# A change to a kernel

A Trainium2 kernel in raw Bass. Each change is traced through the code before it is run; then its result is given, and at the end why.

## The inputs

From the reference program:

~~~python
kernel_name = 'mk_seq_preln_d1_jaxref_r4_332231'
_drawn_inputs = setup_inputs
def setup_inputs(seed: int=0):
    np.random.seed(seed)
    _w = jnp.asarray
    def _L0_attn_setup():
        import jax, jax.numpy as jnp
        import numpy as np
        B, S, QD = (2, 1024, 512)
        H, D = (32, 64)
        INNER = H * D
        key = jax.random.key(seed)
        ks = jax.random.split(key, 6)
        scale = 1.0 / np.sqrt(QD)
        return {'hidden_states': jax.random.normal(ks[0], (B, S, QD), dtype=jnp.float32), 'Wq': jax.random.normal(ks[1], (QD, INNER), dtype=jnp.float32) * scale, 'Wk': jax.random.normal(ks[2], (QD, INNER), dtype=jnp.float32) * scale, 'Wv': jax.random.normal(ks[3], (QD, INNER), dtype=jnp.float32) * scale, 'Wo': jax.random.normal(ks[4], (INNER, QD), dtype=jnp.float32) * (1.0 / np.sqrt(INNER)), 'bo': jax.random.normal(ks[5], (QD,), dtype=jnp.float32) * 0.01}
    _L0_attn_in = _L0_attn_setup()
    def _L0_ffn_setup():
        import jax, jax.numpy as jnp
        import numpy as np
        E, TOP_K, D, H = (8, 2, 512, 352)
        B, S = (2, 512)
        key = jax.random.key(seed)
        ks = jax.random.split(key, 8)
        x = jax.random.normal(ks[0], (B, S, D), dtype=jnp.float32)
        gate_w = jax.random.normal(ks[1], (E, D), dtype=jnp.float32) * (1.0 / np.sqrt(D))
        gate_b = jax.random.normal(ks[2], (E,), dtype=jnp.float32) * 0.01
        bias = jnp.zeros((E,), dtype=jnp.float32)
        w1 = jax.random.normal(ks[3], (E, H, D), dtype=jnp.float32) * (1.0 / np.sqrt(D))
        b1 = jax.random.normal(ks[4], (E, H), dtype=jnp.float32) * 0.01
        w2 = jax.random.normal(ks[5], (E, D, H), dtype=jnp.float32) * (1.0 / np.sqrt(H))
        b2 = jax.random.normal(ks[6], (E, D), dtype=jnp.float32) * 0.01
        return {'x': x, 'gate_w': gate_w, 'gate_b': gate_b, 'bias': bias, 'w1': w1, 'b1': b1, 'w2': w2, 'b2': b2}
    _L0_ffn_in = _L0_ffn_setup()
    _d = {'L0_attn_hidden_states': _L0_attn_in['hidden_states'], 'L0_attn_Wq': _L0_attn_in['Wq'], 'L0_attn_Wk': _L0_attn_in['Wk'], 'L0_attn_Wv': _L0_attn_in['Wv'], 'L0_attn_Wo': _L0_attn_in['Wo'], 'L0_attn_bo': _L0_attn_in['bo'], 'L0_ffn_gate_w': _L0_ffn_in['gate_w'], 'L0_ffn_gate_b': _L0_ffn_in['gate_b'], 'L0_ffn_bias': _L0_ffn_in['bias'], 'L0_ffn_w1': _L0_ffn_in['w1'], 'L0_ffn_b1': _L0_ffn_in['b1'], 'L0_ffn_w2': _L0_ffn_in['w2'], 'L0_ffn_b2': _L0_ffn_in['b2']}
    _x0 = _d['L0_attn_hidden_states']
    _d['L0_attn_hidden_states'] = jax.random.normal(jax.random.fold_in(jax.random.key(seed), 1), (1, 2048, 512), dtype=_x0.dtype)
    del _x0
    return _d
def setup_inputs(seed=0):
    import zlib
    import numpy as np
    out = dict(_drawn_inputs(seed))
    spreads = {'L0_ffn_bias': (0.0, 0.1)}
    factors = {'L0_ffn_b1': 8.0, 'L0_ffn_b2': 8.0}
    for name, (base, spread) in spreads.items():
        noise = np.random.default_rng([zlib.crc32(name.encode()), seed]).standard_normal(out[name].shape)
        drawn = base * np.exp(spread * noise) if base else spread * noise
        out[name] = jnp.asarray(drawn.astype(out[name].dtype))
    for name, factor in factors.items():
        out[name] = (out[name] * factor).astype(out[name].dtype)
    return out
~~~

## The kernel

This version passes the check below. Parts that the changes do not touch are left out, as marked.

~~~python
from contextlib import ExitStack
import concourse.bass as bass
from concourse import mybir
F32 = mybir.dt.float32
F32R = mybir.dt.float32r
BF16 = mybir.dt.bfloat16
F16 = mybir.dt.float16
I32 = mybir.dt.int32
U16 = mybir.dt.uint16
U32 = mybir.dt.uint32
ALU = mybir.AluOpType
ACT = mybir.ActivationFunctionType
AX_X = mybir.AxisListType.X
ds = bass.ds
P = 128
T = 2048
D = 512
INNER = 2048
HD = 64
NT = T // P
FB = D // P
CW = 512
# ... lines 23 to 27 left out
H = 352
EH = E * H
HB = 3
HR = H - 2 * P
W1T = EH // P
NS = T * 2 // P + E - 1
TW = NS + 1
# ... lines 35 to 40 left out
KB = 1024
BASE = 16512
def block_kernel(nc, x, Wq, Wk, Wv, Wo, bo, gate_w, gate_b, gbias, w1, b1, w2, b2, out):
    xnT_dram = nc.dram_tensor("xnT_dram", (NT, P, D), F32, kind="Internal").ap()
    xr_dram = nc.dram_tensor("xr_dram", (ZEROED * P, 2 * D), U16, kind="Internal").ap()
    meta_dram = nc.dram_tensor("meta_dram", (MROWS * P, 2), F32, kind="Internal").ap()
    meta_rows = meta_dram.rearrange("(r p) v -> r (p v)", p=P)
    def sb(name, cols, at, dt=F32, parts=P):
        assert at + (2 if dt in (BF16, F16, U16) else 4) * cols <= 229344 - BASE, name
        return nc.alloc_sbuf_tensor_at(name, [parts, cols], dt, offset=BASE + at)
# ... lines 51 to 88 left out
    xp = sb("xp", 2 * D, 178 * KB, U16)
    xp_last = sb("xp_last", 2 * D, 180 * KB, U16)
# ... lines 91 to 93 left out
    M0 = 200 * KB
    ident = sb("ident", P, M0)
    ones = sb("ones", P, M0 + 512, F32R)
    neg_ident = sb("neg_ident", P, M0 + 512, F32R)
    bd_hi = sb("bd_hi", P, M0 + 1024, F32R)
    bd_lo = sb("bd_lo", P, M0 + 2048, F32R)
    bo_b = sb("bo_b", D, M0 + 3072)
    scores = sb("scores", E, M0 + 5120)
    top8 = sb("top8", E, M0 + 5152)
    topi8 = sb("topi8", E, M0 + 5184, U32)
    gb_b = sb("gb_b", E, M0 + 5760)
    gb2_b = sb("gb2_b", E, M0 + 5792)
    b1_in = sb("b1_in", H, 172 * KB, parts=E)
    gw_in = sb("gw_in", D, 174 * KB, parts=E)
    gwT = sb("gwT", FB * E, M0 + 5216)
    nrec = sb("nrec", 2 * HC, M0 + 5344)
    scores_pe = sb("scores_pe", E, M0 + 5408)
    xn2T = sb("xn2T", D, 201 * KB)
    b2_in = sb("b2_in", P, 174 * KB - 512, parts=FB * E)
    eps = sb("eps", 1, M0 + 5824)
    warm = sb("warm", 1, M0 + 5632)
    st6 = sb("st6", 6, M0 + 5856)
    mv = sb("mv", 2, M0 + 5888)
    rs = sb("rs", 5, M0 + 5920)
    nrm = sb("nrm", 3 * HC, M0 + 5952)
    top = sb("top", NT * E, M0 + 6048)
    topi = sb("topi", NT * E, M0 + 6560, U32)
    slot_token = sb("slot_token", TW, M0 + 7072, I32)
    slot_gate = sb("slot_gate", TW, M0 + 7232)
    tile_expert = sb("tile_expert", TW, M0 + 7392, I32)
    b1T = sb("b1T", HB * E, M0 + 7552)
    b2T = sb("b2T", FB * E, M0 + 7712)
    zero = sb("zero", D, 198 * KB)
    zero16 = sb("zero16", D, 198 * KB + 512, U16)
    w1_hi = sb("w1_hi", FB * EH, 0, F32R)
    w1_lo = sb("w1_lo", FB * EH, 44 * KB, F32R)
    w2_hi = sb("w2_hi", E * HB * D, 88 * KB, F32R)
    w2_lo = sb("w2_lo", E * HB * D, 136 * KB, F32R)
    w1_at = [(n * KB) for n in (152, 154, 156, 158, 190, 192, *range(104, 122, 2), 134, 136, 194, 182, 184, 186, 188)]
    w1_in = [sb(f"w1_in{k}", D, w1_at[k]) for k in range(W1T)]
    W2C = H + 1
    W2M = 156 * KB - 192
    w2_at = [122 * KB, 122 * KB + 5664, W2M + 5664, W2M, W2M + 2 * 5664, W2M + 3 * 5664,
# ... lines 137 to 143 stand in the diff
        at_ = used[0]
        used[0] += -(-(2 if dt is BF16 else 4) * cols // 32) * 32
        assert used[0] <= R2 + 4 * KB
        return sb(name, cols, at_, dt)
    iota_e = small_sb("iota_e", E)
    iota_j = small_sb("iota_j", TW)
    k128 = small_sb("k128", NT)
# ... lines 151 to 154 left out
    before = small_sb("before", P, BF16)
# ... lines 156 to 158 left out
    hot = [small_sb(f"hot{b}", 2 * E) for b in range(2)]
    idx2 = [small_sb(f"idx2{b}", 2) for b in range(2)]
    slot8 = [small_sb(f"slot8{b}", E) for b in range(2)]
    prod = small_sb("prod", 2 * E)
    slot_i = [small_sb(f"slot_i{b}", 2, I32) for b in range(2)]
    vals = [small_sb(f"vals{b}", 4) for b in range(2)]
    iota32 = sb("iota32", P, used[0], I32)
# ... lines 166 to 172 stand in the diff
    add_iota = sb("add_iota", TW, AT_END + 320, I32)
    n_e = small_sb("n_e", E)
    same2 = sb("same2", 2, AT_END + 480)
    add_after = sb("add_after", NS, M0 + 6656, I32)
    add_last = sb("add_last", 1, M0 + 6976, I32)
    far = sb("far", TW, M0 + 6816)
    gate_e = sb("gate_e", TW, M0 + 7840)
    h_in = sb("h_in", H, 186 * KB)
    hT_hi = [sb("hT_hi0", HB * P, 186 * KB + 1408, F32R), sb("hT_hi1", HB * P, M0 + 5120, F32R)]
    gx = sb("gx", D, 189 * KB)
    gT_hi = sb("gT_hi", D, 191 * KB, F32R)
# ... lines 184 to 189 stand in the diff
        def pb(name, n=1):
            return ctx.enter_context(nc.psum_tensor(name, [P, n * 512], F32))
        def sem(name):
            return ctx.enter_context(nc.semaphore(name))
        pA = pb("pA", 4)
        pK = pb("pK", 2)
        pT = pb("pT", 1)
        pX = pb("pX", 1)
# ... lines 198 to 291 left out
        w_lo_ready = sem("w_lo_ready")
# ... lines 293 to 296 left out
        s_meta = [sem(f"s_meta{i}") for i in range(2)]
        s_metain = sem("s_metain")
# ... lines 299 to 308 left out
        after_ready = sem("after_ready")
        meta_put = sem("meta_put")
        ids_ready = sem("ids_ready")
        far_ready = sem("far_ready")
# ... lines 313 to 316 left out
        rows_ready = sem("rows_ready")
        rec_lo = sem("rec_lo")
        rec_hi = sem("rec_hi")
# ... lines 320 to 323 left out
        h_ready = sem("h_ready")
        hT_put = sem("hT_put")
        hT_ready = sem("hT_ready")
        hT_hi_ready = sem("hT_hi_ready")
        hT_lo_ready = sem("hT_lo_ready")
# ... lines 329 to 331 left out
        WSTEPS = W1T + E * HB
        w_bank = lambda k: (pK, pK, pA, pA, pA, pA)[k % 6][:, (0, 1, 0, 1, 2, 3)[k % 6] * 512:((0, 1, 0, 1, 2, 3)[k % 6] + 1) * 512]
        PE_STEPS = [*range(4), 11, 15, 19, 22, 25, 31, 37]
        W1_SUBS = sum(k < W1T for k in PE_STEPS)
        DVE_STEPS = [k for k in range(WSTEPS) if k not in PE_STEPS]
# ... lines 337 to 348 left out
        block = ctx.enter_context(nc.Block(no_gpsimd_drain=True))
        f = lambda a: a.bitcast(F32)
        wide = lambda a, n: a.unsqueeze(2).to_broadcast([P, a.shape[1], n])
        many = lambda a, n: a.unsqueeze(1).to_broadcast([P, n, a.shape[1]])
        by8 = lambda a: a.rearrange("p (n e) -> p n e", e=E)
        tiles_of, up_to, spare, past = (small[:, i * E:(i + 1) * E] for i in range(4))
        blocks = lambda a: a[:, :].rearrange("p (f n) -> p f n", f=FB)
# ... lines 356 to 362 stand in the diff
        words = lambda a: a.bitcast(U16).rearrange("p (n h) -> p h n", h=2)
        @block.sync
        def _(sp):
            def load_wk(c):
                sp.dma_start(wk_in[:, :].rearrange("p (f n) -> p f n", f=FB),
                             Wk[:, c * CW:(c + 1) * CW].rearrange("(f p) n -> p f n", p=P)).then_inc(s_wk, 16)
            for g in range(4):
# ... lines 370 to 429 left out
            sp.dma_start(meta_rows[0:P, :], meta_src[:, :]).then_inc(meta_filled, 16)
            sp.dma_start(meta_rows[P:MROWS, :], meta_src[0:MROWS - P, :]).then_inc(meta_filled, 16)
            sp.wait_ge(zero_ready, 1)
            sp.dma_start(out[T:T + P, :], zero[:, :]).then_inc(dump_stored, 16)
            def load_w1(first, last, s_w1):
                for k in range(first, last):
# ... lines 436 to 463 left out
            def load_w2(e):
                sp.dma_start(w2_in[e][:, :].rearrange("p (f n) -> p f n", f=FB)[:, :, 0:H],
# ... lines 466 to 486 left out
            sp.wait_ge(w_sub_put, 4)
            load_w2(3)
            sp.wait_ge(xn2T_put, 2)
            sp.wait_ge(x2_stored, 16 * NT)
            sp.wait_ge(xp_ready, NT)
            load_w2(5)
            sp.wait_ge(w_put, W1T)
# ... lines 494 to 513 stand in the diff
            sp.wait_ge(x2_stored, 16 * NT)
            sp.wait_ge(dump_stored, 16)
        @block.gpsimd
        def _(pool):
            pool.memset(ident[:, :], 1.0).then_inc(pool_own, 1)
            pool.wait_ge(pool_own, 1)
            pool.affine_select(ident[:, :], ident[:, :], pattern=[[-1, P]], base=0, channel_multiplier=1,
# ... lines 521 to 555 left out
            link(pool.iota(iota32[:, 0:TW], pattern=[[1, TW]], base=0, channel_multiplier=0))
            link(pool.tensor_copy(iota_j[:, :], iota32[:, 0:TW]))
# ... lines 558 to 585 left out
            def put_mask(r, b, stored):
# ... lines 587 to 592 left out
                if stored is not None:
                    pool.wait_ge(s_meta[b], stored)
# ... lines 595 to 599 left out
            def put_rows(r, b):
# ... lines 601 to 603 left out
                for c in range(2):
                    pool.indirect_dma_start(xr_dram, bass.IndirectOffsetOnAxis(slot_i[b][:, c:c + 1].bitcast(U32), 0),
                                            rows[:, :], None).then_inc(s_xr_last if isinstance(r, int) and r == NT - 1 else s_xr, 16)
            def put_meta(b):
                for c in range(2):
                    pool.indirect_dma_start(meta_dram, bass.IndirectOffsetOnAxis(slot_i[b][:, c:c + 1].bitcast(U32), 0),
                                            vals[b][:, 2 * c:2 * c + 2], None).then_inc(s_meta[b], 16)
# ... lines 611 to 636 left out
            def add_out(i):
                if i >= 3:
                    other = pool.value_load(add_after[0:1, i - 1:i], min_val=16, max_val=16 * NS)
                if i == NS - 1:
                    last = pool.value_load(add_last[0:1, 0:1], min_val=16, max_val=16 * NS)
                    pool.wait_ge(s_add[i % 2], last)
                    pool.nop(nofuse=True)
                elif i >= 2:
# ... lines 645 to 648 left out
                elif i >= 1:
                    pool.wait_ge(s_add[1 - i % 2], 16)
                pool.wait_ge(y_ready, i + 1)
                rows = y_last[:, :] if i == NS - 1 else y[i % 2][:, :]
                pool.indirect_dma_start(out, bass.IndirectOffsetOnAxis(slot_token[:, i:i + 1].bitcast(U32), 0),
                                        rows, None, bounds_check=T - 1, oob_is_err=False,
                                        compute_op=ALU.add).then_inc(s_add[i % 2], 16)
            def put_b2(e):
                pool.tensor_copy(w2_in[e][:, :].rearrange("p (f n) -> p f n", f=FB)[:, :, H:H + 1],
# ... lines 658 to 688 left out
            pool.tensor_scalar(meta_row[:, :].unsqueeze(1), row8[:, :, 0:1], float(MROWS - 1), None, ALU.min).then_inc(rows_ready, 1)
# ... lines 690 to 692 left out
            pool.wait_ge(s_xr, 32 * (NT - 1))
            pool.wait_ge(s_xr_last, 32)
            put_b2(7)
            tab(pool.tensor_tensor(by8(cmp[:, :]), wide(iota_j[:, :], E), many(up_to, TW), ALU.subtract))
            tab(pool.tensor_scalar(by8(cmp[:, :]), by8(cmp[:, :]), 0.0, None, ALU.is_ge))
            fold(by8(cmp[:, :]), E)
            tab(pool.tensor_copy(padt[:, :].unsqueeze(2), by8(cmp[:, :])[:, :, 0:1]))
# ... lines 700 to 710 stand in the diff
            tab(pool.tensor_tensor(same[:, :], padt[:, 1:TW], padt[:, 0:NS], ALU.subtract))
            tab(pool.tensor_scalar(same[:, :], same[:, :], 0.0, None, ALU.is_equal))
            tab(pool.tensor_tensor(same2[:, 0:1], padt[:, NS - 1:NS], padt[:, NS - 3:NS - 2], ALU.subtract))
            tab(pool.tensor_scalar(padt[:, 0:NS], padt[:, 0:NS], E - 0.5, None, ALU.is_ge))
            tab(pool.tensor_tensor(same[:, 0:NS - 1], same[:, 0:NS - 1], padt[:, 1:NS], ALU.add))
            tab(pool.tensor_scalar(same[:, :], same[:, :], 1.0, -16.0, ALU.min, ALU.mult))
            tab(pool.tensor_scalar(same2[:, 1:2], same2[:, 0:1], 0.0, None, ALU.is_equal))
            tab(pool.tensor_tensor(same[:, :], same[:, :], add_base[:, :], ALU.add))
            tab(pool.tensor_tensor(same2[:, 0:1], same2[:, 1:2], padt[:, NS - 1:NS], ALU.add))
            tab(pool.tensor_scalar(same2[:, 1:2], same2[:, 0:1], 1.0, -16.0, ALU.min, ALU.mult))
# ... lines 721 to 726 stand in the diff
            pool.wait_ge(s_add[0], 16 * (NS // 2 + 1))
            pool.wait_ge(s_add[1], 16 * (NS // 2))
            pool.dma_reset()
        @block.scalar
        def _(act):
            def split_wk(c, b):
                if c == 0:
# ... lines 734 to 737 left out
                nc.scalar.copy(wk_hi[:, at_:at_ + CW], wk_in[:, b * CW:(b + 1) * CW]).then_inc(wk_hi_ready, 1)
# ... lines 739 to 741 left out
            def put_xnT(t):
                act.wait_ge(xnT_put, t + 1)
                nc.scalar.copy(xnT[:, ds(t * D, D)], pT[:, :]).then_inc(xnT_ready, 1)
            def split_xnT(n, t, b):
# ... lines 746 to 750 left out
                nc.scalar.copy(xnT_hi[:, b * D:(b + 1) * D], xnT[:, ds(t * D, D)]).then_inc(xnT_hi_ready, 1)
            def split_xn(n, t, b):
                if not (isinstance(n, int) and n < 2):
                    act.wait_ge(a_done, n - 1)
                nc.scalar.copy(xn_hi[:, b * D:(b + 1) * D], xn[:, ds(t * D, D)]).then_inc(xn_hi_ready, 1)
            def split_k(n, b):
# ... lines 757 to 759 left out
                nc.scalar.activation(k_hi[:, b * CW:(b + 1) * CW], pK[:, b * 512:(b + 1) * 512],
                                     ACT.Relu).then_inc(k_hi_ready, 1)
            def put_at(c):
                act.wait_ge(a_done, c * NT + NT)
                for b in range(2):
                    i = nc.scalar.copy(at[:, b * CW:(b + 1) * CW], pA[:, b * 512:(b + 1) * 512])
# ... lines 766 to 772 left out
            nc.scalar.copy(xnT_hi[:, 0:D], pT[:, :]).then_inc(xnT_hi_ready, 1)
# ... lines 774 to 785 left out
            nc.scalar.copy(b1T[:, 0:2 * E], pX[:, 32:32 + 2 * E])
            nc.scalar.copy(b1T[0:HR, 2 * E:3 * E], pX[0:HR, 32 + 2 * E:32 + 3 * E])
            nc.scalar.copy(gwT[:, :], pX[:, 96:128])
            nc.scalar.copy(b2T[:, :], pX[:, 64:96]).then_inc(bT_ready, 1)
# ... lines 790 to 804 left out
            def act_operands(n, b, loads):
                act.wait_ge(s_wv[b], loads)
                nc.scalar.copy(wv_hi[:, b * D:(b + 1) * D], wv_in[:, b * D:(b + 1) * D])
                nc.scalar.copy(wo_hi[:, b * D:(b + 1) * D], wo_in[:, b * D:(b + 1) * D]).then_inc(operands_hi, 1)
            def act_pair(n, j):
                nc.scalar.copy(blocks(at_hl)[:, :, 0:P], blocks(at)[:, :, j * P:(j + 1) * P])
                nc.scalar.copy(ks_hl[:, 0:P], kacc[:, ds(n * P, P)]).then_inc(c_hi_ready, 1)
            def act_part(n):
                act.wait_ge(kv_put, n + 1)
                nc.scalar.copy(part[:, :].rearrange("p (a n) -> p a n", a=2), halves(pT)[:, :, P:2 * P]).then_inc(part_ready, 1)
            def act_bd(n):
                act.wait_ge(kv_ready, n + 1)
                for h in range(2):
                    s = slice(h * HD, (h + 1) * HD)
                    i = nc.scalar.copy(bd_hi[s, s], kvT[s, s])
# ... lines 820 to 823 left out
            def act_m(n):
                act.wait_ge(m_put, n + 1)
                nc.scalar.copy(m_hi[:, ds(n * D, D)], m_bank(n)).then_inc(m_hi_ready, 1)
# ... lines 827 to 830 left out
            def act_steps(c, j, last):
                for i in range(4):
                    n = c * NT + 4 * j + i
                    split_k(n, i % 2)
                    split_xnT(n + 2, (i - 2 if last and i >= 2 else 4 * j + (i + 2)), i % 2)
                    if not (isinstance(n, int) and n == NC * NT - 1):
                        split_xn(n + 1, (0 if last and i == 3 else 4 * j + (i + 1)), 1 - i % 2)
                    if isinstance(c, int) and (j, i) in WQ_SPLIT:
# ... lines 839 to 842 left out
                        half_wq(*divmod(WQ_SPLIT.index((j, i)), 2))
# ... lines 844 to 851 left out
            def half_wq(c, h):
                act.wait_ge(s_wq[c], 16)
                s = slice(h * 2 * CW, (h + 1) * 2 * CW)
                nc.scalar.copy(wq_hi[c][:, s], wk_in[:, s]).then_inc(wq_hi_ready, 1)
# ... lines 856 to 866 left out
            def act_q(m, b):
# ... lines 868 to 870 left out
                nc.scalar.activation(q[:, b * CW:(b + 1) * CW], pK[:, b * 512:(b + 1) * 512], ACT.Relu).then_inc(q_ready, 1)
# ... lines 872 to 877 left out
            def act_qsT(m, b):
# ... lines 879 to 881 left out
                nc.scalar.copy(qsT_hi[:, b * CW:(b + 1) * CW], pA[:, (2 + b) * 512:(3 + b) * 512]).then_inc(qsT_hi_ready, 1)
            def act_qx(t, b):
                act.wait_ge(q_put, 7 if isinstance(t, int) and t == 2 else 4 * t - 4)
                act.wait_ge(s_xnTin, 16 * t - 16)
                nc.scalar.copy(xnT_hi[:, b * D:(b + 1) * D], xnT_in[:, :]).then_inc(xnT_hi_ready, 1)
# ... lines 887 to 941 left out
            def put_xn2T(t):
                act.wait_ge(xn2T_put, t + 1)
                act.wait_ge(meta_filled, 32)
                nc.scalar.copy(xn2T[:, :], pT[:, :]).then_inc(xn2T_ready, 1)
            def put_planes(t):
# ... lines 947 to 949 left out
                elif not (isinstance(t, int) and t == 0):
                    act.wait_ge(s_xr, 32 * t)
                to = xp_last if isinstance(t, int) and t == NT - 2 else xp
                nc.scalar.copy(planes(to), words(xn2[:, :])).then_inc(xp_ready, 1)
# ... lines 954 to 974 left out
            for n in range(2):
                i = nc.scalar.copy(gw_bank[n], gw_late[:, n * D:(n + 1) * D])
# ... lines 977 to 1004 left out
            def w_hi(k):
                act.wait_ge(w_put, k + 1)
                src, rows, dst = w_step(k, w1_hi, w2_hi, w_bank(k))
                nc.scalar.copy(dst, src).then_inc(w_hi_ready, 1)
            def w_act_lo(k):
                act.wait_ge(w_sub_put, PE_STEPS.index(k) + 1)
                src, rows, dst = w_step(k, w1_lo, w2_lo, w_bank(k))
                nc.scalar.copy(dst, src).then_inc(w_act_ready, 1)
            act.wait_ge(o_put, NC * NT)
            for k in range(3):
                w_hi(k)
            sqrt_var(2 * NT - 1)
            nc.scalar.activation(warm[:, :], eps[:, :], ACT.Silu)
            w_hi(3)
            w_act_lo(0)
            w_act_lo(1)
            w_hi(4)
            w_act_lo(2)
# ... lines 1023 to 1029 stand in the diff
            def act_rec(i, b):
                act.wait_ge(s_xt[b], 16 * (i // 2) + 16 if isinstance(i, int) else 8 * i + (16 - 8 * b))
                if isinstance(i, int) and i == 0:
                    act.wait_ge(w_put, W1T)
# ... lines 1034 to 1040 stand in the diff
                if not (isinstance(i, int) and i == 0):
                    act.wait_ge(h_put, i)
                nc.scalar.copy(gT_hi[:, :], gx[:, :]).then_inc(gT_hi_ready, 1)
            def act_h(i, b):
                act.wait_ge(h_put, i + 1)
                if isinstance(i, int) and i == 0:
# ... lines 1047 to 1053 stand in the diff
                if not (isinstance(i, int) and i == 0):
                    act.wait_ge(hT_lo_ready, i)
                for n in range(HB):
                    w = min(P, H - n * P)
                    last = nc.scalar.activation(hT[0:w, n * P:(n + 1) * P], pX[0:w, n * P:(n + 1) * P], ACT.Silu,
                                                bias=b1T[0:w, ds(n * E + e, 1)])
                last.then_inc(hT_ready, 1)
            def act_expert(i, b):
                if not isinstance(i, int) or i + 1 < NS:
                    act_gT(i + 1)
                act_h(i, b)
                if not isinstance(i, int) or i + 2 < NS:
# ... lines 1066 to 1082 stand in the diff
            for i in range(NS - 3, NS):
                act_expert(i, i % 2)
        @block.vector
        def _(dve):
            def newton_rstd(n):
                dve.wait_ge(sqrt_ready, n + 1)
                nc.vector.reciprocal(rs[:, 1:2], rs[:, 0:1]).then_inc(rstd_step, 1)
# ... lines 1090 to 1123 left out
            def split_k(n, b):
                dve.wait_ge(k_hi_ready, n + 1)
                s = slice(b * CW, (b + 1) * CW)
                nc.vector.scalar_tensor_tensor(out=k_lo[:, s], in0=pK[:, b * 512:(b + 1) * 512], scalar=0.0,
                                               in1=f(k_hi[:, s]), op0=ALU.max, op1=ALU.subtract
                                               ).then_inc(k_lo_ready, 1)
            def add_k(c, n, b):
# ... lines 1131 to 1135 left out
                nc.vector.scalar_tensor_tensor(out=acc, in0=pK[:, b * 512:(b + 1) * 512], scalar=0.0, in1=acc,
                                               op0=ALU.max, op1=ALU.add).then_inc(kacc_done, 1)
            def put_at(c):
                dve.wait_ge(a_done, c * NT + NT)
                for b in range(2, 4):
                    i = nc.vector.tensor_copy(at[:, b * CW:(b + 1) * CW], pA[:, b * 512:(b + 1) * 512])
# ... lines 1142 to 1204 left out
            def dve_chunk(c):
                for j in range(4):
                    for i in range(4):
# ... lines 1208 to 1213 left out
                        if isinstance(c, int) and (j, i) in WQ_SPLIT:
                            half_wq(*divmod(WQ_SPLIT.index((j, i)), 2))
# ... lines 1216 to 1239 left out
            def dve_qsT(m, b):
                dve.wait_ge(qsT_hi_ready, m + 1)
                s = slice(b * CW, (b + 1) * CW)
                lo(qsT_lo[:, s], pA[:, (2 + b) * 512:(3 + b) * 512], qsT_hi[:, s]).then_inc(qsT_lo_ready, 1)
# ... lines 1244 to 1247 left out
            def residual(t):
# ... lines 1249 to 1252 left out
                o = pA[:, 512:1024] if isinstance(t, int) and t == 1 else pX[:, :]
# ... lines 1254 to 1260 left out
            def dots(t, first, last):
                dve.wait_ge(xn2_ready, t + 1)
                for e in range(first, last):
# ... lines 1264 to 1266 left out
                    elif isinstance(t, int) and t == 1 and e == 0:
# ... lines 1268 to 1331 left out
            nc.vector.tensor_scalar(neg_ident[:, :], ident[:, :], -1.0, None, ALU.mult).then_inc(neg_ready, 1)
# ... lines 1333 to 1404 left out
            nc.vector.tensor_copy(planes(xp), words(xn2[:, :])).then_inc(xp_ready, 1)
            def w_lo(k):
                dve.wait_ge(w_hi_ready, k + 1)
                if k == 32:
                    dve.wait_ge(w_sub_put, PE_STEPS.index(31) + 1)
                if k == WSTEPS - HB - 1:
                    dve.wait_ge(w_put, WSTEPS)
                src, rows, dst = w_step(k, w1_lo, w2_lo, w_bank(k))
                hi = w_step(k, w1_hi, w2_hi, w_bank(k))[2]
                nc.vector.tensor_tensor(dst, src, f(hi), ALU.subtract).then_inc(w_lo_ready, 1)
            v = nc.vector
            lo_steps = lambda a, b: [w_lo(k) for k in range(a, b) if k in DVE_STEPS]
# ... lines 1417 to 1424 left out
                dve.wait_ge(tiles_step, 3)
                v.tensor_tensor(c8, by8(tri8[:, :]), many(tiles_of, E), ALU.mult).then_inc(tiles_step, 1)
                dve.wait_ge(tiles_step, 4)
                v.tensor_reduce(up_to, c8, AX_X, ALU.add).then_inc(up_to_ready, 1)
            put_slot8(NT - 2, 0)
            lo_steps(0, 6)
            put_scores(NT - 1)
# ... lines 1432 to 1438 stand in the diff
                v.memset(hT[96:97, 2 * P:3 * P], 1.0).then_inc(hT_ones, 1)
            def put_gates():
                dve.wait_ge(tanh_ready, 1)
                v.tensor_scalar(slot_gate[:, :], gate_e[:, :], -0.5, 0.5, ALU.mult, ALU.add).then_inc(gates_ready, 1)
            def dve_rec(i, b):
                dve.wait_ge(s_xt[b], 16 * (i // 2) + 16 if isinstance(i, int) else 8 * i + (16 - 8 * b))
                if isinstance(i, int) and i == 0:
                    dve.wait_ge(w_put, W1T)
# ... lines 1447 to 1453 stand in the diff
            def dve_hT(i, b):
                dve.wait_ge(hT_ready, i + 1)
                if not (isinstance(i, int) and i < 2):
                    dve.wait_ge(y_put, i - 1)
                v.tensor_copy(hT_hi[b][:, :], hT).then_inc(hT_hi_ready, 1)
                dve.wait_ge(hT_hi_ready, i + 1)
                lo(hT_lo[b][:, :], hT, hT_hi[b][:, :]).then_inc(hT_lo_ready, 1)
            def dve_y(i, b, added):
                dve.wait_ge(y_put, i + 1)
                if not (isinstance(i, int) and i < 2):
# ... lines 1464 to 1483 stand in the diff
                dve_gT(i + 1)
                dve_rec(i + 2, i - 2)
                dve_y(i - 2, i - 2, 0)
                dve_hT(i, i - 2)
            with dve.Fori(2, (NS - 3) // 2) as h:
                for b in range(2):
                    dve_gT(2 * h + (b + 1))
                    dve_rec(2 * h + (b + 2), b)
                    dve_y(2 * h + (b - 2), b, 16 * h - 16)
                    dve_hT(2 * h + b, b)
            for i in range(NS - 3, NS):
                if i + 1 < NS:
                    dve_gT(i + 1)
                if i + 2 < NS:
                    dve_rec(i + 2, i % 2)
                dve_y(i - 2, i % 2, 16 * ((i - 2) // 2))
                dve_hT(i, i % 2)
            dve_y(NS - 2, 1, 16 * ((NS - 2) // 2))
            dve.wait_ge(y_put, NS)
            v.tensor_scalar(y_last[:, :], y_bank[0], slot_gate[:, NS - 1:NS], None, ALU.mult).then_inc(y_ready, 1)
        @block.tensor
        def _(pe):
            def three(dst, lhs, rhs, start, stop):
                nc.tensor.matmul(dst, lhs[0], rhs[0], start=start, stop=False)
                nc.tensor.matmul(dst, lhs[0], rhs[1], start=False, stop=False)
                return nc.tensor.matmul(dst, lhs[1], rhs[0], start=False, stop=stop)
            def two(pair, at, n):
                return (pair[0][:, at:at + n] if isinstance(at, int) else pair[0][:, ds(at, n)],
                        pair[1][:, at:at + n] if isinstance(at, int) else pair[1][:, ds(at, n)])
            pe.wait_ge(ident_ready, 1)
            def transpose_xn(t, b):
# ... lines 1515 to 1517 left out
                for i in range(FB):
                    last = nc.tensor.transpose(pT[:, i * P:(i + 1) * P], xn[:, t * D + i * P:t * D + (i + 1) * P], ident[:, :])
                last.then_inc(xnT_put, 1)
            def project_k(n, c, b):
# ... lines 1522 to 1524 left out
                for i in range(FB):
                    if isinstance(n, int) and n == 0:
                        pe.wait_ge(wk_lo_ready, i + 1)
                    last = three(pK[:, b * 512:(b + 1) * 512], two((xnT_hi, xnT_lo), b * D + i * P, P),
                                 two((wk_hi, wk_lo), c * (FB * CW) + i * CW, CW), i == 0, i == FB - 1)
                last.then_inc(kproj_done, 1)
            def accumulate_at(n, b, start=False, stop=False):
                pe.wait_ge(xn_lo_ready, n + 1)
                pe.wait_ge(k_lo_ready, n + 1)
                for i in range(FB):
                    last = three(pA[:, i * 512:(i + 1) * 512], two((xn_hi, xn_lo), b * D + i * P, P),
                                 two((k_hi, k_lo), b * CW, CW), start, stop)
                last.then_inc(a_done, 1)
            def keep_clock(n):
                for _ in range(n):
                    nc.tensor.transpose(pA[:, 0:P], ident[:, :], ident[:, :])
# ... lines 1541 to 1545 left out
            for b in range(FB):
                nc.tensor.transpose(pX[:, 96 + b * E:96 + (b + 1) * E], gw_in[:, b * P:(b + 1) * P], ident[0:E, 0:E])
            for b in range(HB):
                w = min(P, H - b * P)
                nc.tensor.transpose(pX[0:w, 32 + b * E:32 + (b + 1) * E], b1_in[:, b * P:b * P + w], ident[0:E, 0:E])
            nc.tensor.transpose(pX[:, 64:96], b2_in[:, :], ident[0:32, 0:32]).then_inc(bT_put, 1)
# ... lines 1552 to 1578 left out
            def pe_m(n, b):
# ... lines 1580 to 1583 left out
                three(m_bank(n), (bd_hi[:, :], bd_lo[:, :]), two((wo_hi, wo_lo), b * D, D), True, True).then_inc(m_put, 1)
# ... lines 1585 to 1604 left out
            def project_q(m, t, c, b):
# ... lines 1606 to 1614 left out
                for i in range(FB):
                    last = three(pK[:, bank * 512:(bank + 1) * 512], two((xnT_hi, xnT_lo), b * D + i * P, P),
                                 two((wq_hi[c], wq_lo[c]), i * CW, CW), i == 0, i == FB - 1)
                last.then_inc(q_put, 1)
            def transpose_qs(m, b):
# ... lines 1620 to 1622 left out
                for j in range(CB):
                    i = nc.tensor.transpose(pA[:, (2 + b) * 512 + j * P:(2 + b) * 512 + (j + 1) * P],
                                            qs[:, b * CW + j * P:b * CW + (j + 1) * P], ident[:, :])
                i.then_inc(qsT_put, 1)
            def times_m(m, c, b, o):
# ... lines 1628 to 1630 left out
                for j in range(CB):
                    last = three(o, two((qsT_hi, qsT_lo), b * CW + j * P, P),
                                 two((m_hi, m_lo), (c * CB + j) * D, D), c == 0 and j == 0, c == NC - 1 and j == CB - 1)
                last.then_inc(o_put, 1)
# ... lines 1635 to 1637 left out
            def first_times(m):
                t, c = FIRST[m]
                times_m(m, c, m % 2, pA[:, 512:1024] if t else pX[:, :])
# ... lines 1641 to 1644 left out
            def transpose_xn2(t):
                pe.wait_ge(xn2_ready, t + 1)
                for i in range(FB):
                    last = nc.tensor.transpose(pT[:, i * P:(i + 1) * P], xn2[:, i * P:(i + 1) * P], ident[:, :])
                last.then_inc(xn2T_put, 1)
            def score(n):
                pe.wait_ge(xn2T_ready, n + 1)
                for i in range(FB):
                    last = nc.tensor.matmul(pT[:, 0:E], xn2T[:, i * P:(i + 1) * P], gwT[:, i * E:(i + 1) * E],
                                            start=i == 0, stop=i == FB - 1)
                last.then_inc(score_put, 1)
# ... lines 1656 to 1694 left out
            times_m(8, 0, 0, pX[:, :])
# ... lines 1696 to 1698 left out
            times_m(9, 1, 1, pX[:, :])
# ... lines 1700 to 1712 left out
            def pe_tile(t, b):
                for c in range(NC):
# ... lines 1715 to 1721 left out
                    times_m(m - 2, (c - 2) % 4, c % 2, pX[:, :])
            for c in range(NC):
# ... lines 1724 to 1731 left out
                times_m(10 + c, (c - 2) % 4, c % 2, pX[:, :])
# ... lines 1733 to 1735 left out
            def raw(k, whole):
                bank = w_bank(k)
                for b in range(FB):
# ... lines 1739 to 1744 left out
                    i = nc.tensor.matmul(bank[0:w, b * P:(b + 1) * P], src, ident[:, :],
                                         is_transpose=True, start=b == 0, stop=whole and b == FB - 1)
                return i
            def w_transpose(k):
# ... lines 1749 to 1757 left out
                if k - 6 in PE_STEPS:
                    pe.wait_ge(w_act_ready, PE_STEPS.index(k - 6) + 1)
                elif k - 6 in DVE_STEPS:
                    pe.wait_ge(w_lo_ready, DVE_STEPS.index(k - 6) + 1)
# ... lines 1762 to 1766 left out
            def subtract_hi(k):
                pe.wait_ge(w_hi_ready, k + 1)
                raw(k, False)
                dst, rows, hi = w_step(k, w1_hi, w2_hi, w_bank(k))
# ... lines 1771 to 1774 left out
            times_m(4 * NT - 2, 2, 0, pX[:, :])
            times_m(4 * NT - 1, 3, 1, pX[:, :])
# ... lines 1777 to 1790 left out
            score(1)
            for k in range(8, 16):
                w_transpose(k)
                if k - 2 in PE_STEPS:
                    subtract_hi(k - 2)
                if k == 14:
                    rank(NT - 1, 1)
# ... lines 1798 to 1805 stand in the diff
                    subtract_hi(k - 2)
# ... lines 1807 to 1824 stand in the diff
                    last = nc.tensor.transpose(pX[0:w, n * P:(n + 1) * P], h_in[:, n * P:n * P + w], ident[:, :])
                last.then_inc(hT_put, 1)
            def pe_y(i, b, e):
                pe.wait_ge(hT_lo_ready, i + 1)
                if isinstance(i, int) and i < 2:
                    pe.wait_ge(w_lo_ready, len(DVE_STEPS))
                    pe.wait_ge(w_act_ready, len(PE_STEPS))
                else:
                    pe.wait_ge(y_ready, i - 1)
                for n in range(HB):
                    w = min(P, W2C - n * P)
                    hs = (hT_hi[b][0:w, n * P:(n + 1) * P], hT_lo[b][0:w, n * P:(n + 1) * P])
                    at_ = e * (HB * D) + n * D
                    last = three(y_bank[b], hs, (w2_hi[0:w, ds(at_, D)], w2_lo[0:w, ds(at_, D)]),
                                 n == 0, n == HB - 1)
                last.then_inc(y_put, 1)
            def expert(i):
                return pe.value_load(tile_expert[0:1, ds(i, 1)], min_val=0, max_val=E - 1)
# ... lines 1843 to 1868 stand in the diff
    import numpy as np
    import concourse.bacc as bacc
    from concourse.bass_utils import run_bass_kernel_spmd as _run
    nc = bacc.Bacc("TRN2", target_bir_lowering=False, num_devices=1)
    arrays, args = {}, []
    for name in _NAMES:
        a = np.ascontiguousarray(inputs["L0_" + name])
# ... lines 1876 to 1883 left out
~~~

## The check

Each version is built for the chip and then run in the instruction-level simulator with its race detector on. The run must end, and the outputs must be finite and agree with the reference within bounds. A version can fail by a data race, a semaphore race, a deadlock, NaN or inf, wrong values, a read of memory that it has not written, or a refusal by the build. The simulator fills memory that was never written with NaN and refuses most reads of bytes that still belong to an earlier tile. The race detector takes semaphore waits and drains, with what follows from them, as order. Queue order serves between TensorE's matmuls and transposes, except in the row-tile case below; on another engine it does not order a compute instruction's write after an earlier compute instruction's read, whatever the distance. It also counts as data races, when nothing orders them, two engines on one PSUM bank and 32-partition quadrant, reads included; two matmuls from different row tiles of one tiling mode into one bank and quadrant; and two Pool instructions in which different Q7 cores both read or both write the same 16 partitions, the cores being counted from each operand's start partition. A wait on an engine's compute instruction covers its earlier compute instructions. Most reads of SBUF or PSUM bytes last written under another tensor's name are refused, padding included.

## Change 1, to the kernel above

~~~diff
--- before.py
+++ after.py
@@ -137,7 +137,7 @@
              W2M + 5 * 5664, W2M + 4 * 5664]
     w2_in = [sb(f"w2_in{e}", FB * W2C, w2_at[e]) for e in range(E)]
     meta_src = sb("meta_src", 2 * P, M0 + 1024)
-    meta_in = sb("meta_in", 2 * P, M0 + 3072)
+    meta_in = sb("meta_in", 2 * P, 199 * KB)
     R2 = 196 * KB
     used = [R2]
     def small_sb(name, cols, dt=F32):
@@ -166,7 +166,7 @@
     cmp = small_sb("cmp", TW * E)
     small = small_sb("small", 6 * E)
     meta_row = sb("meta_row", 1, M0 + 8000, I32)
-    AT_END = M0 + 4096
+    AT_END = 195 * KB + 384
     padt = sb("padt", TW, AT_END)
     add_base = sb("add_base", NS, AT_END + 160)
     same = sb("same", NS, AT_END + 320)
@@ -184,6 +184,7 @@
     gT_lo = sb("gT_lo", D, 193 * KB, F32R)
     hT_lo = [sb("hT_lo0", HB * P, 195 * KB, F32R), sb("hT_lo1", HB * P, 195 * KB + 1536, F32R)]
     xgT = [sb("xgT0", 2 * D, M0 + 1024, U16), sb("xgT1", 2 * D, 184 * KB, U16)]
+    second = sb("second", 2 * D, M0 + 3072, U16)
     y = [sb("y0", D, 198 * KB), sb("y1", D, M0 + 3072)]
     y_last = sb("y_last", D, 189 * KB)
     with ExitStack() as ctx:
@@ -356,7 +357,9 @@
         gw_bank = (pA[:, 0:512], pA[:, 512:1024], gw_late[:, 2 * D:3 * D])
         m_bank = lambda n: pA[:, 0:512] if isinstance(n, int) and n >= NP - 4 else pX[:, :]
         halves = lambda a: a[:, :].rearrange("p (a n) -> p a n", a=2)
-        h_bank = (pK[:, 0:H], pA[:, 0:H])
+        h_bank = lambda i, b: pA[:, 1024:1024 + H] if isinstance(i, int) and i == 0 else (pK[:, 0:H], pA[:, 0:H])[b]
+        planes_of = lambda i, b: second if isinstance(i, int) and i == 1 else xgT[b]
+        meta_bank = pA[:, 1536:1536 + 2 * TW]
         y_bank = (pK[:, 512:1024], pA[:, 512:1024])
         hT = pT[:, 0:HB * P]
         planes = lambda a: a[:, :].rearrange("p (h n) -> p h n", h=2)
@@ -494,20 +497,21 @@
             sp.wait_ge(w_sub_put, W1_SUBS)
             load_w2(6)
             def load_tile(i):
-                if i == 0:
-                    sp.wait_ge(rows_ready, 1)
-                elif i == 1:
+                if i == 3:
                     sp.wait_ge(w_put, WSTEPS - HB)
-                else:
+                if i >= 2:
                     sp.wait_ge(rec_lo, i - 1)
                     sp.wait_ge(rec_hi, i - 1)
                 row = sp.value_load(meta_row[i:i + 1, 0:1], min_val=0, max_val=MROWS - 1)
-                sp.dma_start_transpose(xgT[i % 2][:, :].rearrange("p (c n) -> p c n", n=P),
+                sp.dma_start_transpose(planes_of(i, i % 2)[:, :].rearrange("p (c n) -> p c n", n=P),
                                        xr_dram[ds(row * P, P), :]).then_inc(s_xt[i % 2], 16)
             sp.wait_ge(s_xr, 32 * (NT - 1))
             sp.wait_ge(s_xr_last, 32)
+            sp.wait_ge(rows_ready, 1)
+            for i in range(2):
+                load_tile(i)
             load_w2(7)
-            for i in range(NS):
+            for i in range(2, NS):
                 load_tile(i)
             sp.wait_ge(s_add[0], 16 * (NS // 2 + 1))
             sp.wait_ge(s_add[1], 16 * (NS // 2))
@@ -700,11 +704,6 @@
             pool.tensor_scalar(tile_expert[:, :], padt[:, :], float(E - 1), None, ALU.min).then_inc(experts_ready, 1)
             for b in range(2):
                 put_meta(b)
-            pool.wait_ge(rows_ready, 1)
-            for b in range(2):
-                pool.wait_ge(s_meta[b], 16 * NT)
-            pool.indirect_dma_start(meta_in[:, :], None, meta_rows, bass.IndirectOffsetOnAxis(meta_row[:, :].bitcast(U32), 0)
-                                    ).then_inc(s_metain, 16)
             pool.wait_ge(experts_ready, 1)
             tab(pool.iota(add_iota[:, :], pattern=[[16, TW // 2], [0, 2]], base=16, channel_multiplier=0))
             tab(pool.tensor_copy(add_base[:, :], add_iota[:, 0:NS]))
@@ -721,6 +720,11 @@
             tab(pool.tensor_scalar(add_last[:, :], same2[:, 1:2], float(16 * (NS // 2)), None, ALU.add))
             pool.tensor_copy(add_after[:, :], same[:, :]).then_inc(after_ready, 1)
             pool.wait_ge(after_ready, 1)
+            pool.wait_ge(rows_ready, 1)
+            for b in range(2):
+                pool.wait_ge(s_meta[b], 16 * NT)
+            pool.indirect_dma_start(meta_in[:, :], None, meta_rows, bass.IndirectOffsetOnAxis(meta_row[:, :].bitcast(U32), 0)
+                                    ).then_inc(s_metain, 16)
             pool.wait_ge(ids_ready, 1)
             for i in range(NS):
                 add_out(i)
@@ -1023,7 +1027,7 @@
             put_xn2T(1)
             w_hi(5)
             w_act_lo(3)
-            for k in range(6, 41):
+            for k in range(6, 40):
                 w_hi(k)
                 if k - 2 in PE_STEPS:
                     w_act_lo(k - 2)
@@ -1034,7 +1038,7 @@
                     act.wait_ge(w_sub_put, W1_SUBS)
                 else:
                     act.wait_ge(gT_lo_ready, i)
-                nc.scalar.copy(words(gx[:, :])[:, 0, :], planes(xgT[b])[:, 0, :]).then_inc(rec_lo, 1)
+                nc.scalar.copy(words(gx[:, :])[:, 0, :], planes(planes_of(i, b))[:, 0, :]).then_inc(rec_lo, 1)
             def act_gT(i):
                 act.wait_ge(rec_hi, i + 1)
                 act.wait_ge(rec_lo, i + 1)
@@ -1047,7 +1051,7 @@
                     act.wait_ge(w_put, WSTEPS - HB)
                 else:
                     act.wait_ge(hT_put, i)
-                nc.scalar.copy(h_in[:, :], h_bank[b]).then_inc(h_ready, 1)
+                nc.scalar.copy(h_in[:, :], h_bank(i, b)).then_inc(h_ready, 1)
             def act_silu(i):
                 e = act.value_load(tile_expert[0:1, ds(i, 1)], min_val=0, max_val=E - 1)
                 act.wait_ge(hT_put, i + 1)
@@ -1066,17 +1070,17 @@
                     act_rec(i + 2, b)
                 act_silu(i)
             act_rec(0, 0)
-            w_hi(41)
+            w_hi(40)
             act_gT(0)
-            for k in range(42, WSTEPS):
+            for k in range(41, WSTEPS):
                 w_hi(k)
             act_rec(1, 1)
             act.wait_ge(experts_ready, 1)
             act.wait_ge(hT_ones, 2)
             act_expert(0, 0)
+            act_expert(1, 1)
             act.wait_ge(far_ready, 1)
             nc.scalar.activation(gate_e[:, :], far[:, :], ACT.Tanh, scale=0.5).then_inc(tanh_ready, 1)
-            act_expert(1, 1)
             with act.Fori(1, (NS - 3) // 2) as h:
                 for b in range(2):
                     act_expert(2 * h + b, b)
@@ -1432,7 +1436,7 @@
             lo_steps(6, 11)
             put_slot8(NT - 1, 1)
             tiles_per_expert()
-            lo_steps(11, 41)
+            lo_steps(11, 40)
             def hT_fill():
                 v.memset(hT[96:128, 2 * P:3 * P], 0.0).then_inc(hT_ones, 1)
                 dve.wait_ge(hT_ones, 1)
@@ -1447,7 +1451,7 @@
                     dve.wait_ge(w_sub_put, W1_SUBS)
                 else:
                     dve.wait_ge(gT_lo_ready, i)
-                v.tensor_copy(words(gx[:, :])[:, 1, :], planes(xgT[b])[:, 1, :]).then_inc(rec_hi, 1)
+                v.tensor_copy(words(gx[:, :])[:, 1, :], planes(planes_of(i, b))[:, 1, :]).then_inc(rec_hi, 1)
             def dve_gT(i):
                 dve.wait_ge(gT_hi_ready, i + 1)
                 lo(gT_lo[:, :], gx[:, :], gT_hi[:, :]).then_inc(gT_lo_ready, 1)
@@ -1464,20 +1468,22 @@
                     dve.wait_ge(s_add[b], added)
                 v.tensor_scalar(y[b][:, :], y_bank[b], slot_gate[:, ds(i, 1)], None, ALU.mult).then_inc(y_ready, 1)
             dve_rec(0, 0)
-            w_lo(41)
+            w_lo(40)
             dve_gT(0)
-            for k in range(42, WSTEPS):
+            for k in range(41, WSTEPS):
                 w_lo(k)
             dve_rec(1, 1)
             hT_fill()
+            dve_gT(1)
+            dve_rec(2, 0)
+            dve.wait_ge(after_ready, 1)
+            dve_hT(0, 0)
+            dve_gT(2)
+            dve_rec(3, 1)
+            dve_hT(1, 1)
             dve.wait_ge(meta_put, 1)
-            v.tensor_copy(slot_token[:, :], pX[:, 0:TW]).then_inc(ids_ready, 1)
-            v.tensor_copy(far[:, :], pX[:, TW:2 * TW]).then_inc(far_ready, 1)
-            dve.wait_ge(after_ready, 1)
-            for i in range(2):
-                dve_gT(i + 1)
-                dve_rec(i + 2, i)
-                dve_hT(i, i)
+            v.tensor_copy(slot_token[:, :], meta_bank[:, 0:TW]).then_inc(ids_ready, 1)
+            v.tensor_copy(far[:, :], meta_bank[:, TW:2 * TW]).then_inc(far_ready, 1)
             put_gates()
             dve.wait_ge(gates_ready, 1)
             for i in range(2, 4):
@@ -1798,8 +1804,8 @@
             def meta_transpose():
                 pe.wait_ge(s_metain, 16)
                 m = meta_in[0:TW, :].rearrange("p (r v) -> p r v", v=2)
-                nc.tensor.transpose(pX[:, 0:TW], m[:, :, 0], ident[0:TW, 0:TW])
-                nc.tensor.transpose(pX[:, TW:2 * TW], m[:, :, 1], ident[0:TW, 0:TW]).then_inc(meta_put, 1)
+                nc.tensor.transpose(meta_bank[:, 0:TW], m[:, :, 0], ident[0:TW, 0:TW])
+                nc.tensor.transpose(meta_bank[:, TW:2 * TW], m[:, :, 1], ident[0:TW, 0:TW]).then_inc(meta_put, 1)
             for k in range(16, WSTEPS - 2):
                 w_transpose(k)
                 if k - 2 in PE_STEPS:
@@ -1807,18 +1813,18 @@
             def pe_h(i, b, e):
                 pe.wait_ge(gT_lo_ready, i + 1)
                 if isinstance(i, int) and i < 2:
-                    pe.wait_ge(w_lo_ready, DVE_STEPS.index(44 if i else 42) + 1)
+                    pe.wait_ge(w_lo_ready, DVE_STEPS.index(44 if i else 40) + 1)
                 else:
+                    if isinstance(i, int) and i == 2:
+                        pe.wait_ge(w_lo_ready, len(DVE_STEPS))
                     pe.wait_ge(h_ready, i - 1)
                 for n in range(FB):
-                    last = three(h_bank[b], two((gT_hi, gT_lo), n * P, P), two((w1_hi, w1_lo), e * H + n * EH, H),
+                    last = three(h_bank(i, b), two((gT_hi, gT_lo), n * P, P), two((w1_hi, w1_lo), e * H + n * EH, H),
                                  n == 0, n == FB - 1)
                 last.then_inc(h_put, 1)
             def pe_hT(i):
                 pe.wait_ge(h_ready, i + 1)
-                if isinstance(i, int) and i == 0:
-                    pe.wait_ge(far_ready, 1)
-                else:
+                if not (isinstance(i, int) and i == 0):
                     pe.wait_ge(hT_ready, i)
                 for n in range(HB):
                     w = min(P, H - n * P)
@@ -1843,26 +1849,29 @@
             for k in range(WSTEPS - 2, WSTEPS):
                 w_transpose(k)
             pe.wait_ge(experts_ready, 1)
-            pe_h(0, 0, expert(0))
+            first, next_ = expert(0), expert(1)
+            pe_h(0, 0, first)
+            pe_hT(0)
+            pe_h(1, 1, next_)
+            third = expert(2)
+            pe_hT(1)
             meta_transpose()
-            pe_hT(0)
-            pe_h(1, 1, expert(1))
-            pe_hT(1)
+            pe_h(2, 0, third)
+            def y_then_h(i, b):
+                this, following = expert(i - 2), expert(i + 1)
+                pe_y(i - 2, b, this)
+                pe_hT(i)
+                pe_h(i + 1, 1 - b, following)
             for i in range(2, 4):
-                pe_h(i, i % 2, expert(i))
-                pe_y(i - 2, i % 2, expert(i - 2))
-                pe_hT(i)
+                y_then_h(i, i % 2)
             with pe.Fori(2, NS // 2) as h:
                 for b in range(2):
-                    i = 2 * h + b
-                    pe_h(i, b, expert(i))
-                    pe_y(2 * h + (b - 2), b, expert(2 * h + (b - 2)))
-                    pe_hT(i)
-            pe_h(NS - 1, 0, expert(NS - 1))
+                    y_then_h(2 * h + b, b)
             pe_y(NS - 3, 0, expert(NS - 3))
+            last = expert(NS - 2), expert(NS - 1)
             pe_hT(NS - 1)
-            pe_y(NS - 2, 1, expert(NS - 2))
-            pe_y(NS - 1, 0, expert(NS - 1))
+            pe_y(NS - 2, 1, last[0])
+            pe_y(NS - 1, 0, last[1])
 _NAMES = ["attn_hidden_states", "attn_Wq", "attn_Wk", "attn_Wv", "attn_Wo", "attn_bo",
           "ffn_gate_w", "ffn_gate_b", "ffn_bias", "ffn_w1", "ffn_b1", "ffn_w2", "ffn_b2"]
 def kernel(**inputs):
~~~

### Trace

1. The hunks in order, with NS=39, TW=40, WSTEPS=46:
- `meta_in` moves to 199 KB.
- `AT_END` moves to 195 KB+384, with `padt`, `add_base`, `same`, `add_iota` and `same2`.
- `second` is new at M0+3072.
- `h_bank` is redefined; `planes_of` and `meta_bank` are new.
- SP loads tiles 0 and 1 before `load_w2(7)`. The `w_put` wait moves from tile 1 to tile 3.
- Pool's `s_meta` waits and the `meta_in` gather move behind `after_ready`.
- The ACT and DVE split point moves from step 41 to step 40. `act_expert(1,1)` moves ahead of the tanh.
- DVE runs `dve_hT(0)` and `dve_hT(1)` before `meta_put`.
- PE puts `meta_transpose` after `pe_hT(1)`, drops the `far_ready` wait and rotates its loop to y, hT, next h.

2. PSUM banks. `w_bank(40)` is pA bank 2, 41 is pA bank 3, 42 is pK bank 0, 44 is pA bank 0. `pe_h(0)` writes pA bank 2 after `DVE_STEPS.index(40) + 1`, and `w_lo(40)` itself follows `w_hi(40)`. `pe_h(1)` writes pA bank 0 after step 44. `meta_bank` is pA bank 3, written after that same wait, so step 41 is covered. `pe_h(2)` waits `len(DVE_STEPS)` before pK bank 0. These close.

3. Weight steps. Does `range(6, 40)` lose an ACT lo step? The last trip k=39 does `w_act_lo(37)`, the final entry of `PE_STEPS`. DVE `lo_steps(11, 40)` then `w_lo(40)` and 41 to 45 is complete. The guard at k=42 still waits `w_put` 46. Closed.

4. `second` takes M0+3072 to M0+5120, over `bo_b` and `y1`. SP waits `s_xr` 480 and `s_xr_last` 32 first. The last rows come from xn2, so the residuals that read `bo_b` are over. `y1` is written after `y_put` 2, which needs gT(1), and `act_gT(1)` waits `rec_lo` and `rec_hi` 2. Closed. `xgT1` at 184 KB lies over `w2_in6` (187872 to 193520 bytes), whose steps are 40 to 42. Tile 3 waits `w_put` 43, which covers them.

5. `s_xt[1]`: tile 1 brings 16, tile 3 brings 32. Tile 3 is issued after `rec_lo` and `rec_hi` reach 2, so the wait for 16 cannot be met by tile 3. Closed.

6. The new `AT_END` tables cover 195 KB+384 to +872. `w1_in17` sits at 194 to 196 KB, so is `padt` written after transpose 17? The earlier `put_b2(7)` writes column H of `w2_in7` (182208 to 187856 bytes). Its last two such columns, at 186440 and 187852, lie in `w1_in18` at 182 KB. For the passing kernel this write had to follow transpose 18, which on PE follows 17. So `padt` is ordered too. Afterwards `hT_lo0` overwrites the tables in `dve_hT(0)`, behind `dve.wait_ge(after_ready, 1)`, and the wait covers Pool's earlier compute. Closed for those tables.

7. `meta_in` at 199 KB lies inside `zero` (198 to 200 KB), which the dump DMA reads. `y0` lay over `zero` in the passing kernel, so that overwrite was ordered after the dump's read. Whether that order reaches Pool is in left-out lines and stays open. `y0` overwrites `meta_in` after DVE's `meta_put` wait, so that side closes.

8. The removed block carried `pool.wait_ge(s_meta[b], 16 * NT)`. What did those waits protect? `put_meta(b)` issues DMAs that read `slot_i[b]` as offsets and `vals[b]` as data. The DMAs finish asynchronously, and `s_meta` shows it. Before the change the chain was `s_meta` → gather → `s_metain` → `meta_transpose` → `meta_put` → DVE, and both `dve_hT` calls stood behind it.

9. Now DVE does `dve.wait_ge(after_ready, 1)`, `dve_hT(0, 0)`, `dve_gT(2)`, `dve_rec(3, 1)`, `dve_hT(1, 1)`, and only then `dve.wait_ge(meta_put, 1)`. `after_ready` comes from Pool's `tensor_copy(add_after...)`, and the `s_meta` waits are now after it. The printed Pool lines between `put_meta` and `after_ready` wait on `experts_ready` and the tab chain, which are compute. The Trainium skill's DMA page says the ordering available for a DMA is its full completion semaphore; having issued it proves nothing.

10. Do the bytes overlap? `hT_lo1` is at 195 KB+1536, which is 196 KB+512, for 1536 bytes, up to 198 KB. Small tables start at 196 KB, padded to 32 bytes. The printed ones are `iota_e` 32, `iota_j` 160, `k128` 64, `before` 256, `hot` 128, `idx2` 64, `slot8` 64 and `prod` 64, so `slot_i` begins at 832+U and `vals` ends at 960+U, with U the left-out tables. The overlap with offsets 512 to 2048 fails only if U ≥ 1216. The cap from the assert, after `cmp` 1280 and `small` 192, is U ≤ 1664. Seven lines are left out, and tables of the sizes seen (E×E words 256 bytes, a bf16 [P,P] 256 bytes) would have to fill at least 1216 bytes of it. So `slot_i` and `vals` very probably lie inside `hT_lo1`.

11. Is another path to `dve_hT(1)` ordered by the metadata DMAs? It waits `hT_ready` 2, from ACT silu(1), PE `pe_hT(1)`, `pe_h(1)` and gT(1), back to `s_xt` and SP's waits on `s_xr`, `s_xr_last` and `rows_ready`. `tile_expert` adds `experts_ready`, which precedes `put_meta`. None of these is `s_meta` or `s_metain`. ACT's link to the last `put_meta` DMAs, `far_ready`, now follows `act_expert(1, 1)`. PE's `meta_transpose` follows `pe_hT(1)`.

12. Deadlock check. `dve_hT(0)` needs silu(0), `act_h(0)` and `pe_hT(0)`, all free of metadata. `act_gT(2)` needs `h_put` 2, so `pe_h(1)` with `gT_lo_ready` 2. DVE gives that before blocking. After `meta_put`, `far_ready` frees ACT and `tanh_ready` frees DVE. In a middle trip i=10, PE does y(8), hT(10), h(11). h(11) waits `gT_lo_ready` 12, DVE's first act of that trip, and `h_ready` 10. The last loop trip i=37 issues h(38), then y(36), hT(38), y(37), y(38) follow. No cycle.

13. Weighing. Banks, steps and semaphore counts close. The fault is the write of `hT_lo1` in `dve_hT(1, 1)` over `slot_i`/`vals`, with nothing between it and the SBUF reads of the last `put_meta` DMAs. The detector goes by order, so a DMA that happens to be quick would not excuse it. The open `zero`/`meta_in` question would be of the same kind. The one doubt is the size of the left-out small tables. The forecast is a data race.

Verdict before the run: it fails with a data race (chance of passing: 24 in 100).

### Result

The version failed with a data race.

~~~text
RaceCondition: Single-core race (core 0)
WRITE(hT_lo1_212) without proper synchronization with prior op READ(slot_i0_187) that updates s_meta0 to 240, but this WRITE only waited on s_meta0 >= 224.
Prior Instruction I-1674 :  PL DMACopy out=[dt.float32@meta_dram_set:[[2, 17536], [1, 2]]] in=[dt.float32@vals0_189_set:[[4, 128], [1, 2]], dt.uint32@slot_i0_187_set:[[2, 128], [1, 1]], R[Pool_last_index_1672]] queue=qPoolDynamic mode=Copy oob_is_err=True cce_op=AluOpType.bypass single_packet=False ant_dge_precooked=False  update:S[s_meta0]+=16
Current Instruction I-6137 : DVE TensorTensor wait:S[hT_hi_ready]>=2 out=[dt.float32r@hT_lo1_212_set:[[384, 128], [1, 384]]] in=[dt.float32@pT_set:[[512, 128], [1, 384]], dt.float32@hT_hi1_207_set:[[384, 128], [1, 384]]] op=AluOpType.subtract  update:S[hT_lo_ready]++1
~~~

## Trying a fix

Steps 8 to 11 found this fault: `hT_lo1` is written while a `put_meta(0)` DMA, raising `s_meta0` to 240, may still read `slot_i0`; 224 was the write's best wait. DVE needs both full counts, 256, immediately before `dve_hT(1, 1)`. Step 7's unsettled `zero` read gets its own `dump_stored` wait.

~~~diff
--- before.py
+++ after.py
@@ -721,4 +721,5 @@
             pool.tensor_copy(add_after[:, :], same[:, :]).then_inc(after_ready, 1)
             pool.wait_ge(after_ready, 1)
+            pool.wait_ge(dump_stored, 16)
             pool.wait_ge(rows_ready, 1)
             for b in range(2):
@@ -1481,4 +1482,6 @@
             dve_gT(2)
             dve_rec(3, 1)
+            for b in range(2):
+                dve.wait_ge(s_meta[b], 16 * NT)
             dve_hT(1, 1)
             dve.wait_ge(meta_put, 1)
~~~

Both `s_meta` counts end at 256, so the waits cover every `slot_i` and `vals` read before `hT_lo1` is written. No cycle arises: Pool issues both last `put_meta` calls before `after_ready`, which DVE already awaits, and SP issues the dump without needing Pool's gather. `dve_hT(0, 0)` stays ahead of the metadata. The remaining risk is a left-out tensor under `meta_in` or the moved tables, or a later race hidden by this one. Passing is more likely than not. Chance of passing: 74 in 100.

The patched version passed the check.

The run confirms that the `s_meta` waits cure the reported race; the patched version was not run on a chip. They give up part of the overlap: `dve_hT(1, 1)` now waits for the last metadata scatters, though still not for the gather or `meta_transpose`. The `dump_stored` wait guesses at left-out lines and may add order not needed.

## Why change 1 failed

The deciding rule comes from the Trainium skill's DMA page: only the full completion semaphore shows a DMA finished. Before the change, Pool's waits for `16 * NT`, the gather, `s_metain` and `meta_put` stood before both `dve_hT` calls. A chip has the same hazard: overwritten offsets or values would misplace or corrupt metadata.

The trace in hindsight. The forecast of a data race was right, and by the real cause: steps 8 to 10 decided it. The sums for `slot_i` at 832+U and escape only at U ≥ 1216 hold. Step 10's cap of 1664 is 32 bytes too high: it leaves out `n_e`, a further `small_sb` of 32 bytes under the same assert, so the cap is 1632. The conclusion is unaffected.

Step 11's "None of these is `s_meta`" holds for the semaphores it names, but the step misses that the wait order still carried an earlier count of `s_meta0`: the message gives 224, and only the last two increments were missing.

Step 10 rested on the left-out tables; the message settles it for `slot_i0`. Step 6 leaned on the earlier kernel having passed, and step 9 only on printed Pool lines. Step 7's doubt over `zero` and `meta_in` is closed in the patched version by the `dump_stored` wait; whether it was needed is not shown by that run. Step 7 could have gone further: by step 10's sums `cmp` runs past 198 KB into `zero`, and Pool writes all of `cmp` before the gather. The earlier kernel passed with that write, so the dump's read was very probably ordered before the gather already.

To carry over. When a wait on a DMA's completion semaphore is moved later, list the buffers that the DMA reads, an indirect DMA's offsets included, and check every write over them that the move leaves ahead of the wait for a path from the full count of the last such read, since a path from a previous round's wait falls short.
